# A change to a kernel

A Trainium2 kernel in raw Bass. Each change is traced through the code before it is run; then its result is given, and at the end why.

## The inputs

From the reference program:

~~~python
kernel_name = 'mk_vit_tower_d1_tok_img768_r4_8af5f6'
~~~

The reference program's inputs, by name, type and shape:

~~~text
x: float32 [32, 3, 96, 96]
L0_tok_proj_w: float32 [192, 768]
L0_tok_proj_b: float32 [192]
L0_attn_ww1: float32 [2304, 192]
L0_attn_ww2: float32 [192, 768]
L0_attn_bb2: float32 [192]
L0_attn_sx1: float32 []
L0_attn_zx1: float32 []
L0_attn_sw1: float32 []
L0_attn_zw1: float32 []
L0_attn_sq: float32 []
L0_attn_zq: float32 []
L0_attn_sk: float32 []
L0_attn_zk: float32 []
L0_attn_sa: float32 []
L0_attn_za: float32 []
L0_attn_sv: float32 []
L0_attn_zv: float32 []
L0_attn_sx2: float32 []
L0_attn_zx2: float32 []
L0_attn_sw2: float32 []
L0_attn_zw2: float32 []
L0_ffn_Wg: float32 [192, 4]
L0_ffn_bg: float32 [4]
L0_ffn_W1: float32 [4, 192, 768]
L0_ffn_b1: float32 [4, 768]
L0_ffn_W2: float32 [4, 768, 192]
L0_ffn_b2: float32 [4, 192]
~~~

## The kernel

This version passes the check below. Parts that the changes do not touch are left out, as marked.

~~~python
from contextlib import ExitStack
import concourse.bass as bass
from concourse import mybir
F32 = mybir.dt.float32
BF16 = mybir.dt.bfloat16
F16 = mybir.dt.float16
I16 = mybir.dt.int16
I32 = mybir.dt.int32
U32 = mybir.dt.uint32
ALU = mybir.AluOpType
ACT = mybir.ActivationFunctionType
AX = mybir.AxisListType
P = 128
ROUND = 1.5 * 2.0 ** 23
QMAX = 15.0
EPS = 1e-5
WSCALE = 64.0
YB = 4
NCONST = 3 + 4 + 3 + 4 + 12 + 1 + 12 + 4
X1, W1Q, QQ, KQ, AQ, VQ, X2, W2Q = range(8)
def vit_kernel(nc, patches_d, proj_w_d, proj_b_d, quant_d, ww1_d, ww2_d, bb2_d,
               gate_w_d, gate_b_d, w1_d, b1_d, w2_d, b2_d, out_d):
    _, TT, KE, _ = patches_d.shape
    T = TT * P
    E = proj_w_d.shape[2]
    EC = E // 2
    TAIL = E - P
    NTOK = 36
    IMGS = T // NTOK
    PAIRS = IMGS // 2
    HEADS, DH = 12, 64
    INNER = HEADS * DH
    HB = INNER // P
    _, NEXP, HM = b1_d.shape
    HID = HM * P
    CH = 288
# ... lines 37 to 39 left out
    HT = HEADS * NTOK
    TRI = 3
    TR = TRI * NTOK
    TRIS = HEADS // TRI
    G3 = HEADS // (2 * TRI)
    SG = 2 * TRIS
# ... lines 46 to 53 stand in the diff
    QG, VG = HB // 2, PPC
    with ExitStack() as ctx:
        def sb(name, shape, dt=F32):
            return ctx.enter_context(nc.sbuf_tensor(name, shape, dt))
        def sem(name):
            return ctx.enter_context(nc.semaphore(name))
        def psum(name, shape):
            return ctx.enter_context(nc.psum_tensor(name, shape, F32))
        lin_bank = [psum(f"lin_bank{i}", [P, 2, 512]) for i in range(2)]
# ... lines 63 to 78 stand in the diff
        bb2 = sb("bb2", [P, E])
        quant = sb("quant", [P, 16])
        early = sb("early", [P, 6 * INNER])
        ww1 = early[0:EC].rearrange("p (c n) -> p c n", c=2)
        ww1q = sb("ww1q", [EC, 2, 3 * INNER], BF16)
        ww2 = sb("ww2", [P, HB, E])
        ww2q = sb("ww2q", [P, HB, E], BF16)
        inv = sb("inv", [P, 8])
# ... lines 87 to 90 left out
        sxw, rq, rk, rv, cexp, ro, so, tmp = (fac[:, i:i + 1] for i in range(8))
# ... lines 92 to 94 left out
        before = sb("before", [P, P], BF16)
        ones = sb("ones", [P, P], BF16)
        row = sb("row", [P, TT, ROW])
        row16 = row[:].rearrange("p t n -> p (t n)").bitcast(F16).rearrange("p (t n) -> p t n", t=TT)
        blank = sb("blank", [P, ROW])
        stats = sb("stats", [P, 2, 6])
        mv = sb("mv", [P, TT, 2])
        veps = sb("veps", [P, TT])
        rstd = sb("rstd", [P, TT])
        rscale = sb("rscale", [P, TT])
        nhalf = sb("nhalf", [P, 1])
# ... lines 106 to 120 left out
        den = sb("den", [P, 2, SG])
        rden = sb("rden", [P, 2, SG])
        dif = sb("dif", [P, 2, SG * NTOK])
        ex = sb("ex", [P, 2, SG * NTOK])
        aint = sb("aint", [P, 2, SG * NTOK], I16)
        aq = sb("aq", [P, 2, SG * NTOK], BF16)
        aT = sb("aT", [P, 2, HT], BF16)
# ... lines 128 to 134 stand in the diff
        earlier = sb("earlier", [P, NEXP, NEXP])
        tile_no = sb("tile_no", [P, SLOT_TILES])
        logit = sb("logit", [P, TT, NEXP])
        isbest = sb("isbest", [P, TT, NEXP])
        best = sb("best", [P, TT])
        onehot = sb("onehot", [P, TT + 1, NEXP], BF16)
        ntile = sb("ntile", [P, NEXP], I32)
        first = sb("first", [P, NEXP])
        prod = sb("prod", [P, NEXP, NEXP])
        place = sb("place", [P, TT, NEXP])
# ... lines 145 to 154 left out
        slot_row = sb("slot_row", [P, SLOT_TILES], I32)
        b1 = sb("b1", [P, NEXP, HM])
        b2 = sb("b2", [P, NEXP, E])
        w1 = sb("w1", [P, NEXP, 3, HID], F16)
        w2 = early[:].bitcast(F16).rearrange("p (e m s n) -> p e m s n", e=NEXP, s=2, m=HM)
# ... lines 160 to 170 stand in the diff
        xT = late[:, x0:x0 + 3 * 2 * P].bitcast(F16).rearrange("p (b s n) -> p b s n", b=3, s=4)
        y0 = x0 + 3 * 2 * P
        yo = late[:, y0:y0 + YB * E].rearrange("p (b n) -> p b n", b=YB)
        hres = late[:, y0 + YB * E:y0 + (YB + 2) * E].rearrange("p (b n) -> p b n", b=2)
        g0 = y0 + (YB + 2) * E
        g = late[:, g0:g0 + 2 * HID].rearrange("p (b m n) -> p b m n", b=2, m=HM)
        slots_d = nc.dram_tensor("slots", (SLOTS, ROW), F32).ap()
# ... lines 178 to 182 left out
        w1_in = [sem(f"w1_in{e}") for e in range(NEXP)]
        w2_in = [sem(f"w2_in{e}") for e in range(NEXP)]
        patch_in = [sem(f"patch_in{t}") for t in range(TT)]
        ww1_in = [sem(f"ww1_in{s}") for s in range(3)]
        xs_in = [sem(f"xs_in{j}") for j in range(SLOT_TILES)]
        pool_step, nought_ok, ident_ok, pad_ok, qpad_ok, blank_ok, const_ok, setup, scales_ok, psum_clear = map(sem, (
            "pool_step", "nought_ok", "ident_ok", "pad_ok", "qpad_ok", "blank_ok", "const_ok", "setup", "scales_ok", "psum_clear"))
        w_int, w_quant, emb_ps, h_ok, stat_ok, aggr_ok, var_ok, rstd_ok, rscale_ok, norm_ok, xq_ok = map(sem, (
            "w_int", "w_quant", "emb_ps", "h_ok", "stat_ok", "aggr_ok", "var_ok", "rstd_ok", "rscale_ok",
            "norm_ok", "xq_ok"))
        hb_ok, xqT_ps, xqT_ok = map(sem, ("hb_ok", "xqT_ps", "xqT_ok"))
        lin_ps, lin_int, q_ok, k_ok, v_ok = map(sem, ("lin_ps", "lin_int", "q_ok", "k_ok", "v_ok"))
        s_ps, mx_ok, dif_ok, ex_ok, den_ok, rden_ok, aint_ok, aq_ok = map(sem, (
            "s_ps", "mx_ok", "dif_ok", "ex_ok", "den_ok", "rden_ok", "aint_ok", "aq_ok"))
        aT_ps, aT_ok, o_ps, o_int, o_ok = map(sem, ("aT_ps", "aT_ok", "o_ps", "o_int", "o_ok"))
        pr_ps, h2_ok, xn_ok, xhi_ok, xlo_ok, xnT_ps, xnT_ok, gate_ps = map(sem, (
            "pr_ps", "h2_ok", "xn_ok", "xhi_ok", "xlo_ok", "xnT_ps", "xnT_ok", "gate_ps"))
        whi_ok, wlo_ok, route, onehot_ok, count_ps, logit_ok, slot_ok, slot_row_ok, expert_ok = map(sem, (
# ... lines 201 to 207 stand in the diff
            if i == -0.5:
                return [("v", 0, n) for n in range(VG - 2)]
            out = []
            c, r = divmod(i, PPC)
# ... lines 212 to 221 left out
        def tiles_at(i, delay):
            return [t for t in range(TT) if i - delay == 4 + min(2 * t, PAIRS - 2)]
        lin_no, lin_order = {}, []
# ... lines 225 to 228 left out
        SPLITS = [(1, e, c) for e in range(NEXP) for c in range(2)] + [(2, e, c) for e in range(NEXP) for c in range(2)]
        EARLY = 2 * NEXP
        def split_views(n):
            which, e, c = SPLITS[n]
            if which == 1:
                return w1f[:, e, c], w1[:, e, 2 * c], w1[:, e, 1 + c]
# ... lines 235 to 242 stand in the diff
            if s < 3:
                cols = slice(s * INNER, (s + 1) * INNER)
                return W1Q, ww1[:, c, cols], wint[0:EC, n % 2], ww1q[:, c, cols]
            ms = slice(c * HB // 2, (c + 1) * HB // 2)
# ... lines 247 to 252 left out
        def groups(x):
            return x.rearrange("p (h n) -> p h n", n=NTOK)
        block = ctx.enter_context(nc.Block())
        @block.sync
        def _(sp):
            sp.dma_start(quant[:], quant_d.partition_broadcast(P)).then_inc(quant_in, 16)
# ... lines 259 to 267 left out
            sp.dma_start(ww2[:], ww2_d).then_inc(ww2_in, 16)
            sp.dma_start(gate_w[:], gate_w_d).then_inc(gate_in, 16)
            sp.dma_start(gate_b[:], gate_b_d.partition_broadcast(P)).then_inc(gate_in, 16)
            for e in range(NEXP):
                sp.wait_ge(emb_ps, 2 * e + 2)
                sp.dma_start(w1f[:, e, 0], w1_d[0:P, e]).then_inc(w1_in[e], 16)
                for half in range(2):
                    sp.dma_start(w1f[half * TAIL:(half + 1) * TAIL, e, 1], w1_d[P:E, e]).then_inc(w1_in[e], 16)
            sp.dma_start(b1[:], b1_d).then_inc(b12_in, 16)
            sp.dma_start(b2[:], b2_d.rearrange("e n -> (e n)").partition_broadcast(P)).then_inc(b12_in, 16)
            sp.wait_ge(blank_ok, 2)
            tiles = SLOTS // P // BLANKS
            for b in range(BLANKS):
                sp.dma_start(slots_d[b * tiles * P:(b + 1) * tiles * P, :].rearrange("(j p) n -> p j n", p=P),
                             blank[:].unsqueeze(1).to_broadcast([P, tiles, ROW])).then_inc(blank_out, 16)
# ... lines 283 to 296 stand in the diff
            steps = [0]
            def step(ins):
                steps[0] += 1
                ins.then_inc(pool_step, 1)
                pool.wait_ge(pool_step, steps[0])
            gp.memset(nought[:], 0.0).then_inc(nought_ok, 1)
# ... lines 303 to 305 left out
            gp.tensor_copy(identb[:], ident[:]).then_inc(ident_ok, 1)
            gp.tensor_copy(identh[:], ident[:]).then_inc(ident_ok, 1)
            gp.memset(nhalf[:], -0.5).then_inc(ident_ok, 1)
# ... lines 309 to 335 left out
            for j in range(SLOT_TILES):
                gp.memset(tile_no[:, j:j + 1], float(j)).then_inc(const_ok, 1)
                gp.memset(tile_row[:, j:j + 1], float(j * P - T)).then_inc(const_ok, 1)
            for e in range(NEXP):
                gp.memset(region[:, e:e + 1], float(e * TT)).then_inc(const_ok, 1)
            def scale(t):
                pool.wait_ge(var_ok, TT + t + 1)
                gp.tensor_tensor(rstd[:, t:t + 1], veps[:, t:t + 1], nhalf[:], ALU.pow).then_inc(rstd_ok, 1)
            def scatter(w, t0, t1):
                pool.wait_ge(blank_out, 16 * BLANKS)
                pool.wait_ge(const_ok, NCONST)
                pool.wait_ge(xlo_ok, t1)
                pool.wait_ge(xhi_ok, 2 * t1)
                pool.wait_ge(slot_ok, w + 1)
                for t in range(t0, t1):
# ... lines 351 to 367 stand in the diff
                pool.wait_ge(stored[b], 16 * (SLOT_TILES // YB))
        @block.scalar
        def _(act):
            a = nc.scalar
            def weights(n):
                s, w, wi, _ = weight_views(n)
                if WCH[n][0] < 3:
                    act.wait_ge(ww1_in[WCH[n][0]], 16)
                if 2 <= n < 6:
                    act.wait_ge(w_quant, n - 1)
                a.activation(wi, w, ACT.Copy, scale=inv[0:w.shape[0], s:s + 1]).then_inc(w_int, 1)
# ... lines 379 to 383 left out
            def linear(x):
                kind, c, n = x
                j = lin_no[x]
                bank = lin_bank[j % 2]
                act.wait_ge(lin_ps, j + 1)
                if kind == "v":
# ... lines 390 to 394 left out
                    a.activation(vint[:, p % 2].rearrange("p (s n) -> p s n", s=2), bank[:, :, 0:INNER // 2],
                                 ACT.Copy, scale=rv).then_inc(lin_int, 1)
# ... lines 397 to 399 left out
                if kind == "k":
                    a.activation(kint[:, 2 * n:2 * n + 2], bank[:, :, 0:CH], ACT.Copy, scale=rk).then_inc(lin_int, 1)
                    return
                a.activation(qint[:, :, :, n], bank[:, :, 0:CH].rearrange(
                                 "p g (i n) -> p g i n", n=NTOK), ACT.Copy, scale=rq).then_inc(lin_int, 1)
            def split_high(n):
                if n < EARLY:
                    act.wait_ge(w1_in[SPLITS[n][1]], 48)
                else:
# ... lines 409 to 414 stand in the diff
            pads = xqT[:].rearrange("p c i n -> p (c i n)").bitcast(F32)
            a.copy(pads, nought[0:EC].to_broadcast([EC, pads.shape[1]])).then_inc(pad_ok, 1)
            act.wait_ge(scales_ok, 1)
# ... lines 418 to 426 left out
                linear(x)
            tokens_T(1)
            act.wait_ge(ww2_in, 16)
# ... lines 430 to 441 stand in the diff
                for x in lin_groups(i)[:1]:
# ... lines 443 to 479 stand in the diff
            act.wait_ge(expert_ok, 1)
            experts = load_experts(mybir.EngineType.Activation)
            def slots_T(j):
                act.wait_ge(slotT_ps, j + 1)
                if j >= 3:
                    act.wait_ge(up_ps, (j - 2) * HM)
                bank = slotT_bank[j % 2][:, 0:2 * P].bitcast(F16)
                a.copy(xT[:, j % 3], bank.rearrange("p (s n) -> p s n", s=4)).then_inc(slotT_ok, 1)
# ... lines 488 to 500 left out
        def _(dve):
# ... lines 502 to 526 left out
            def clip(out, x, s, n=P, base=0):
                return d.tensor_scalar(out, x, lo[base:base + n, s:s + 1], hi[base:base + n, s:s + 1],
                                       ALU.max, ALU.min)
# ... lines 530 to 533 left out
            def moments(t, n):
                d.bn_stats(stats[:, n % 2], row[:, t, 0:E]).then_inc(stat_ok, 1)
            def variance(t, n):
                dve.wait_ge(stat_ok, n + 1)
                d.bn_aggr(mv[:, t], stats[:, n % 2]).then_inc(aggr_ok, 1)
            def guard(t, n):
                dve.wait_ge(aggr_ok, n + 1)
                d.tensor_scalar(veps[:, t:t + 1], mv[:, t, 1:2], EPS, None, ALU.add).then_inc(var_ok, 1)
# ... lines 542 to 574 left out
            def split_low(n):
                w, whi, wlo = split_views(n)
                dve.wait_ge(whi_ok, n + 1)
                rows = slice(TAIL if SPLITS[n][0] == 1 and SPLITS[n][2] else 0, P)
                d.scalar_tensor_tensor(wlo[rows], w[rows], WSCALE, whi[rows], ALU.mult, ALU.subtract).then_inc(wlo_ok, 1)
            def row_max(i):
                dve.wait_ge(s_ps, i + 1)
                d.tensor_reduce(mx[0:TR, i % 2], groups(score_bank[0:TR, 0:SG * NTOK]), AX.X, ALU.max).then_inc(mx_ok, 1)
            def less_max(i):
                dve.wait_ge(mx_ok, i + 1)
                if i >= 2:
                    dve.wait_ge(ex_ok, i - 1)
                d.tensor_tensor(groups(dif[0:TR, i % 2]), groups(score_bank[0:TR, 0:SG * NTOK]),
                                mx[0:TR, i % 2].unsqueeze(2).to_broadcast([TR, SG, NTOK]),
                                ALU.subtract).then_inc(dif_ok, 1)
# ... lines 590 to 615 left out
            def rstep(ins):
                routed[0] += 1
                ins.then_inc(route, 1)
                dve.wait_ge(route, routed[0])
            def each_expert(x, n):
                return x.unsqueeze(2).to_broadcast([P, n, NEXP])
            def each_tile(x, n):
                return x.unsqueeze(1).to_broadcast([P, n, NEXP])
            def choose(w):
                t0, t1 = WAVES[w]
                n, ts = t1 - t0, slice(t0, t1)
                if w == 0:
# ... lines 628 to 639 stand in the diff
                rstep(d.tensor_tensor(logit[:, ts], isbest[:, ts], each_tile(prio[:], n), ALU.mult))
                rstep(d.tensor_reduce(best[:, ts], logit[:, ts], AX.X, ALU.max))
# ... lines 642 to 664 stand in the diff
                    token_scale(TT - 1)
                    round_tokens(TT - 1)
                    clip_tokens(TT - 1)
# ... lines 668 to 714 stand in the diff
                    if x[0] != "v":
# ... lines 716 to 733 stand in the diff
                                  ALU.is_ge))
            rstep(d.tensor_reduce(expert_f[:], started[:], AX.X, ALU.add))
            rstep(d.tensor_tensor(start_of[:], started[:], each_tile(first[:], SLOT_TILES), ALU.mult))
            rstep(d.tensor_reduce(first_of[:], start_of[:], AX.X, ALU.max))
# ... lines 738 to 748 stand in the diff
                dve.wait_ge(down_ps, j + 1)
                if j >= YB:
                    dve.wait_ge(stored[j % YB], 16 * (j // YB))
                d.scalar_tensor_tensor(yo[:, j % YB], down_bank[j % 2][:, 0:E], 1.0 / WSCALE, hres[:, j % 2],
                                       ALU.mult, ALU.add).then_inc(y_ok, 1)
            def g_high(j, half):
                ms = slice(half * HM // 2, (half + 1) * HM // 2)
                dve.wait_ge(g_ok, j * HM + ms.stop)
# ... lines 757 to 759 left out
            def g_low(j, half):
                ms = slice(half * HM // 2, (half + 1) * HM // 2)
                dve.wait_ge(ghi_ok, 2 * j + half + 1)
# ... lines 763 to 776 left out
        def _(pe):
            mm = nc.tensor.matmul
# ... lines 779 to 814 left out
            def scores(p):
                c, r = divmod(p, PPC)
                if p == 0:
                    pe.wait_ge(h_ok, 6)
                if r == 0:
                    pe.wait_ge(q_ok, 2 * c + 2)
                    pe.wait_ge(k_ok, c + 1)
                for par in range(2):
                    i = 2 * r + par
                    cols = slice(i * NTOK, (i + 1) * NTOK)
                    for g in range(G3):
                        for tri in range(2):
                            s0 = ((par * G3 + g) * 2 + tri) * NTOK
                            for x in range(2):
                                part = 2 * tri + x
                                q0 = (g * CI + i) * 4 * TR + part * TR
                                last = mm(score_bank[:, s0:s0 + NTOK], q[:, c % 2, q0:q0 + P],
                                          k[:, c % 2, TRI * g + tri + x, cols], start=x == 0, stop=x == 1)
                last.then_inc(s_ps, 1)
            def probs_T(p):
                pe.wait_ge(aq_ok, p + 1)
                if p >= 1:
                    pe.wait_ge(aT_ok, p)
                for t in tiles_at(p, 3):
                    pe.wait_ge(xnT_ok, t + 1)
                pe.wait_ge(xqT_ok, min(max(2, p + 2), CHUNKS))
                dst = probT_bank[:, 0:HT // 2].bitcast(BF16)
                for n in range(TRIS):
                    for par in range(2):
                        sg = par * TRIS + n
                        last = nc.tensor.transpose(dst[64 * par:64 * par + NTOK, n * TR:(n + 1) * TR],
                                                   aq[0:TR, p % 2, sg * NTOK:(sg + 1) * NTOK], identb[0:TR, 0:TR])
                last.then_inc(aT_ps, 1)
            def attend(p):
                pe.wait_ge(aT_ok, p + 1)
                pe.wait_ge(v_ok, p + 1)
                if p == 0:
                    pe.wait_ge(h_ok, TT)
                if p >= 1:
                    pe.wait_ge(o_int, p)
                for m in range(HB):
                    for hp in range(2):
                        for par in range(2):
                            rows = slice(64 * par, 64 * par + NTOK)
                            h = 2 * m + hp
                            last = mm(head_bank[DH * hp:DH * hp + DH, par, m * NTOK:(m + 1) * NTOK],
                                      v[rows, p % VB, h * DH:(h + 1) * DH],
                                      aT[rows, p % 2, h * NTOK:(h + 1) * NTOK], start=True, stop=True)
                last.then_inc(o_ps, 1)
# ... lines 864 to 873 stand in the diff
                for m in range(HB):
                    last = mm(proj_bank[t], oT[:, m, t * P:(t + 1) * P], ww2q[:, m], start=m == 0,
                              stop=m == HB - 1)
                last.then_inc(pr_ps, 1)
            def norm_T(t):
                if 1 <= t < TT - 1:
                    pe.wait_ge(xnT_ok, t)
                pe.wait_ge(xn_ok, t + 1)
                for c in range(2):
                    last = nc.tensor.transpose(xnT_bank[t][0:EC, c * P:(c + 1) * P],
                                               xn[:, t % 2, c * EC:(c + 1) * EC], ident[:])
                last.then_inc(xnT_ps, 1)
# ... lines 886 to 897 stand in the diff
                t0, t1 = WAVES[w]
                end = t1 + (t1 == TT)
# ... lines 900 to 906 stand in the diff
                    mm(bank[:, s:end], ones[:], onehot[:, t:t + 1].to_broadcast([P, end - s, NEXP]), start=False, stop=False)
                mm(bank[:, t0:t1], ones[:],
                   region[:].unsqueeze(1).to_broadcast([P, t1 - t0, NEXP]), start=False, stop=True).then_inc(count_ps, 1)
            pe.wait_ge(proj_in, 16)
            pe.wait_ge(psum_clear, 1)
            for t in range(TT):
# ... lines 913 to 922 left out
                    tokens_T(1)
                if t == 7:
                    scores(0)
# ... lines 926 to 939 stand in the diff
                    pe.wait_ge(aT_ok, i - 1)
# ... lines 941 to 970 stand in the diff
            def up_weights(j, part, m):
                return w1[:, bass.ds(experts[j], 1), part, m * P:(m + 1) * P].rearrange("p e n -> p (e n)")
            def down_weights(j, m):
                return w2[:, bass.ds(experts[j], 1), m].rearrange("p e s n -> p (e s n)")
# ... lines 975 to 979 left out
            def up(j, m):
# ... lines 981 to 983 left out
                for x, (part, piece) in enumerate(PASSES):
                    last = mm(up_bank[n % 4][:, 0:P], up_weights(j, part, m), xT[:, j % 3, piece],
                              start=x == 0, stop=x == len(PASSES) - 1)
                last.then_inc(up_ps, 1)
            def down(j, m, following):
# ... lines 989 to 1001 left out
                last = mm(down_bank[j % 2][:, 0:E], gs[:, j % 2, 1, m], we[:, 0:E], start=False, stop=m == HM - 1)
# ... lines 1003 to 1073 left out
~~~

## The check

Each version is built for the chip and then run in the instruction-level simulator with its race detector on. The run must end, and the outputs must be finite and agree with the reference within bounds. A version can fail by a data race, a semaphore race, a deadlock, NaN or inf, wrong values, a read of memory that it has not written, or a refusal by the build. The simulator fills memory that was never written with NaN and refuses most reads of bytes that still belong to an earlier tile.

## Change 1, to the kernel above

~~~diff
--- before.py
+++ after.py
@@ -46,8 +46,9 @@
     SLOT_TILES = (T + NEXP * (P - 1)) // P
     SLOTS = (NEXP - 1) * T + SLOT_TILES * P
     BLANKS = 3
-    EARLY_GATES = 3
+    GATES_AT = 12
     WAVES = [(0, 5), (5, 7), (7, TT)]
+    FREE_TILES = 5
     IDX = 2 * E + TAIL
     ROW = IDX + 4
     HI, LO = 2 * E, 2 * E + 2 * P
@@ -63,16 +64,15 @@
         score_bank = psum("score_bank", [P, 512])
         probT_bank = psum("probT_bank", [P, 512])
         head_bank = psum("head_bank", [P, 2, 512])
-        proj_bank = [score_bank[:, SG * NTOK:SG * NTOK + E]] * (TT - 1) + [lin_bank[0][:, 0, 0:E]]
+        proj_bank = [score_bank[:, SG * NTOK:SG * NTOK + E]] * (TT - 2) + [lin_bank[0][:, 0, 0:E], head_bank[:, 1, 0:E]]
         xnT_bank = [probT_bank[:, 256:512]] * (TT - 1) + [lin_bank[1][:, 0, 0:256]]
         emb_bank = [head_bank[:, 0], head_bank[:, 1], score_bank[:]] * 2 + [head_bank[:, 0], head_bank[:, 1], head_bank[:, 0]]
         xqT_bank = probT_bank[0:EC].bitcast(BF16)[:, 0:2 * 3 * P].rearrange("p (c n) -> p c n", c=2)
         up_bank = [lin_bank[i // 2][:, i % 2] for i in range(4)]
         slotT_bank = [score_bank[:], probT_bank[:]]
         down_bank = [head_bank[:, 0], head_bank[:, 1]]
-        count_bank = [lin_bank[0][:, half, 0:(TT + 1) * 4].rearrange("p (t e) -> p t e", e=4) for half in (1, 1, 0)]
-        gate_early = score_bank[:, 480:480 + EARLY_GATES * 4].rearrange("p (t e) -> p t e", e=4)
-        gate_late = lin_bank[1][:, 1, 0:TT * 4].rearrange("p (t e) -> p t e", e=4)
+        count_bank = lin_bank[0][:, 1, 0:(TT + 1) * 4].rearrange("p (t e) -> p t e", e=4)
+        gate_bank = lin_bank[1][:, 1, 0:TT * 4].rearrange("p (t e) -> p t e", e=4)
         patches = sb("patches", [P, TT, KE, P])
         proj_w = sb("proj_w", [P, KE, E])
         proj_b = sb("proj_b", [P, E])
@@ -128,7 +128,7 @@
         oint = sb("oint", [P, 2, HB, 4 * NTOK], I16)
         oT = sb("oT", [P, HB, T], BF16)
         xn = sb("xn", [P, 2, E])
-        xnT = sb("xnT", [EC, 2, 2, P])
+        xnT = sb("xnT", [EC, 3, 2, P])
         gate_w = sb("gate_w", [EC, 2, NEXP])
         gate_b = sb("gate_b", [P, NEXP])
         prio = sb("prio", [P, NEXP])
@@ -160,11 +160,10 @@
         warm = sb("warm", [1, 1])
         flat = patches[:].rearrange("p t k n -> p (t k n)")
         w1f = flat[:, 0:NEXP * 2 * HID].rearrange("p (e c n) -> p e c n", e=NEXP, c=2)
-        w2f = flat[:, 0:NEXP * 2 * HID].rearrange("p (e n) -> p e n", e=NEXP)[:, :, 0:HM * E].rearrange(
-            "p e (m n) -> p e m n", m=HM)
-        nx = SLOT_TILES * ROW
-        xs = flat[:, 0:nx].rearrange("p (j n) -> p j n", n=ROW)
-        xs16 = flat[:, 0:nx].bitcast(F16).rearrange("p (j n) -> p j n", n=2 * ROW)
+        w2f = flat[:, 0:NEXP * HM * E].rearrange("p (e m n) -> p e m n", e=NEXP, m=HM)
+        def xs(j):
+            at = NEXP * HM * E + j * ROW if j < FREE_TILES else (j - FREE_TILES) * ROW
+            return flat[:, at:at + ROW]
         late = q[:].rearrange("p b n -> p (b n)").bitcast(F32)
         gs = late[:, 0:2 * HID].bitcast(F16).rearrange("p (b s m n) -> p b s m n", b=2, s=2, m=HM)
         x0 = 2 * HID
@@ -201,7 +200,7 @@
             "whi_ok", "wlo_ok", "route", "onehot_ok", "count_ps", "logit_ok", "slot_ok", "slot_row_ok", "expert_ok"))
         slotT_ps, slotT_ok, up_ps, g_ok, ghi_ok, glo_ok, down_ps, res_ok, y_ok = map(sem, (
             "slotT_ps", "slotT_ok", "up_ps", "g_ok", "ghi_ok", "glo_ok", "down_ps", "res_ok", "y_ok"))
-        STEPS = PAIRS + 7
+        STEPS = PAIRS - 1
         def lin_groups(i):
             if i == -1:
                 return [("q", 0, n) for n in range(QG)] + [("k", 0, n) for n in range(QG)]
@@ -235,8 +234,7 @@
             ms = slice(c * HM // 2, (c + 1) * HM // 2)
             return w2f[:, e, ms], w2[:, e, ms, 0], w2[:, e, ms, 1]
         def splits_at(i):
-            return [n for n in range(len(SPLITS)) if i == (n // 2 if n < EARLY else 7 + n)]
-        CHOOSE_AT, COUNT_AT, PLACE_AT = {17: 0, 20: 1}, {17: 0, 21: 1}, {18: 0, 21: 1}
+            return [n for n in range(len(SPLITS)) if i == (n // 2 if n < EARLY else 3 + n)]
         WCH = [(s, c) for s in range(3) for c in range(2)] + [(3, c) for c in range(2)]
         def weight_views(n):
             s, c = WCH[n]
@@ -283,14 +281,16 @@
             for e in range(NEXP):
                 sp.wait_ge(wlo_ok, 2 * e + 2)
                 sp.dma_start(w2f[:, e], w2_d[:, e]).then_inc(w2_in[e], 16)
-            sp.wait_ge(wlo_ok, len(SPLITS))
+            sp.wait_ge(wlo_ok, EARLY)
             sp.wait_ge(slot_row_ok, 1)
             at = nc.values_load_multi_w_load_instructions(slot_row[0:1, :], engines=[mybir.EngineType.SP], min_val=0,
                                                           max_val=SLOTS - P, skip_runtime_bounds_check_because=(
                                                               "each tile lies in its expert's region or behind it"))[1]
             sp.wait_ge(scattered, 16 * TT)
             for j in range(SLOT_TILES):
-                sp.dma_start(xs[:, j], slots_d[bass.ds(at[j], P), :]).then_inc(xs_in[j], 16)
+                if j == FREE_TILES:
+                    sp.wait_ge(wlo_ok, len(SPLITS))
+                sp.dma_start(xs(j), slots_d[bass.ds(at[j], P), :]).then_inc(xs_in[j], 16)
         @block.gpsimd
         def _(pool):
             gp = nc.gpsimd
@@ -351,17 +351,20 @@
                     gp.indirect_dma_start(out=slots_d, out_offset=bass.IndirectOffsetOnAxis(ap=slot[:, t:t + 1], axis=0),
                                           in_=row[:, t, :], in_offset=None,
                                           bounds_check=SLOTS - 1, oob_is_err=False).then_inc(scattered, 16)
-            for t in range(TT):
+            for t in range(6):
                 scale(t)
-                if t == 6:
-                    scatter(0, 0, 3)
+            scatter(0, 0, 2)
+            scale(6)
+            scatter(0, 2, 3)
+            pool.wait_ge(var_ok, 2 * TT)
+            gp.tensor_tensor(rstd[:, 7:TT], veps[:, 7:TT], nhalf[:].to_broadcast([P, 2]), ALU.pow).then_inc(rstd_ok, 2)
             scatter(0, 3, 5)
             scatter(1, 5, 7)
             scatter(2, 7, TT)
             for j in range(SLOT_TILES):
                 pool.wait_ge(y_ok, j + 1)
                 gp.indirect_dma_start(out=out_d, out_offset=bass.IndirectOffsetOnAxis(
-                                          ap=xs[:, j, IDX:IDX + 1].bitcast(I32), axis=0),
+                                          ap=xs(j)[:, IDX:IDX + 1].bitcast(I32), axis=0),
                                       in_=yo[:, j % YB, :], in_offset=None,
                                       bounds_check=T - 1, oob_is_err=False).then_inc(stored[j % YB], 16)
             for b in range(YB):
@@ -409,6 +412,35 @@
                     act.wait_ge(w2_in[SPLITS[n][1]], 16)
                 w, whi, _ = split_views(n)
                 a.activation(whi, w, ACT.Copy, scale=WSCALE).then_inc(whi_ok, 1)
+            def exponential(p):
+                act.wait_ge(dif_ok, p + 1)
+                if p >= 2:
+                    act.wait_ge(aint_ok, p - 1)
+                a.activation(ex[0:TR, p % 2], dif[0:TR, p % 2], ACT.Exp, scale=cexp[0:TR]).then_inc(ex_ok, 1)
+            def output(p):
+                act.wait_ge(o_ps, p + 1)
+                if p == 0:
+                    act.wait_ge(w_quant, len(WCH))
+                if p >= 4 and p % 2 == 0:
+                    act.wait_ge(o_ok, p // 2 - 1)
+                dst = oint[:, p // 2 % 2, :, (p % 2) * 2 * NTOK:(p % 2 + 1) * 2 * NTOK]
+                a.activation(dst.rearrange("p m (r n) -> p r m n", r=2),
+                             head_bank[:, :, 0:HB * NTOK].rearrange("p r (m n) -> p r m n", m=HB),
+                             ACT.Copy, scale=ro).then_inc(o_int, 1)
+            def norm_high(t):
+                act.wait_ge(xn_ok, t + 1)
+                a.copy(row16[:, t, HI:HI + E], xn[:, t % 2]).then_inc(xhi_ok, 1)
+                a.copy(row16[:, t, HI + E:HI + 2 * P], xn[:, t % 2, P:E]).then_inc(xhi_ok, 1)
+            def probs_T(p):
+                act.wait_ge(aT_ps, p + 1)
+                if p >= 2:
+                    act.wait_ge(o_ps, p - 1)
+                a.copy(aT[:, p % 2], probT_bank[:, 0:HT // 2].bitcast(BF16)).then_inc(aT_ok, 1)
+            def norm_T(t):
+                act.wait_ge(xnT_ps, t + 1)
+                if t >= 3:
+                    act.wait_ge(gate_ps, t - 2)
+                a.copy(xnT[:, t % 3], xnT_bank[t][0:EC].rearrange("p (c n) -> p c n", c=2)).then_inc(xnT_ok, 1)
             act.wait_ge(nought_ok, 1)
             blocks = q[:].rearrange("p b n -> p (b n)").bitcast(F32)
             a.copy(blocks, nought[:].to_broadcast([P, blocks.shape[1]])).then_inc(qpad_ok, 1)
@@ -430,12 +462,7 @@
             weights(6)
             weights(7)
             for i in range(STEPS):
-                if i < PAIRS:
-                    b = i % 2
-                    act.wait_ge(dif_ok, i + 1)
-                    if i >= 2:
-                        act.wait_ge(aint_ok, i - 1)
-                    a.activation(ex[0:TR, b], dif[0:TR, b], ACT.Exp, scale=cexp[0:TR]).then_inc(ex_ok, 1)
+                exponential(i)
                 if i == 0:
                     for x in lin_groups(-0.5):
                         linear(x)
@@ -443,37 +470,37 @@
                     linear(x)
                 if 2 <= i < CHUNKS:
                     tokens_T(i)
-                p = i - 2
-                if 0 <= p < PAIRS:
-                    act.wait_ge(o_ps, p + 1)
-                    if p == 0:
-                        act.wait_ge(w_quant, len(WCH))
-                    if p >= 4 and p % 2 == 0:
-                        act.wait_ge(o_ok, p // 2 - 1)
-                    dst = oint[:, p // 2 % 2, :, (p % 2) * 2 * NTOK:(p % 2 + 1) * 2 * NTOK]
-                    a.activation(dst.rearrange("p m (r n) -> p r m n", r=2),
-                                 head_bank[:, :, 0:HB * NTOK].rearrange("p r (m n) -> p r m n", m=HB),
-                                 ACT.Copy, scale=ro).then_inc(o_int, 1)
+                if i >= 2:
+                    output(i - 2)
                 for x in lin_groups(i)[1:]:
                     linear(x)
                 for t in tiles_at(i, 2):
-                    act.wait_ge(xn_ok, t + 1)
-                    a.copy(row16[:, t, HI:HI + E], xn[:, t % 2]).then_inc(xhi_ok, 1)
-                    a.copy(row16[:, t, HI + E:HI + 2 * P], xn[:, t % 2, P:E]).then_inc(xhi_ok, 1)
-                p = i - 1
-                if 0 <= p < PAIRS:
-                    act.wait_ge(aT_ps, p + 1)
-                    if p >= 2:
-                        act.wait_ge(o_ps, p - 1)
-                    a.copy(aT[:, p % 2], probT_bank[:, 0:HT // 2].bitcast(BF16)).then_inc(aT_ok, 1)
+                    norm_high(t)
+                if i >= 1:
+                    probs_T(i - 1)
                 for t in tiles_at(i, 3):
-                    act.wait_ge(xnT_ps, t + 1)
-                    if t >= 2:
-                        act.wait_ge(gate_ps, t - 1)
-                    a.copy(xnT[:, t % 2], xnT_bank[t][0:EC].rearrange(
-                        "p (c n) -> p c n", c=2)).then_inc(xnT_ok, 1)
+                    norm_T(t)
                 for n in splits_at(i):
                     split_high(n)
+            output(13)
+            exponential(15)
+            norm_T(4)
+            probs_T(14)
+            output(14)
+            probs_T(15)
+            norm_high(5)
+            output(15)
+            norm_T(5)
+            split_high(12)
+            split_high(13)
+            split_high(14)
+            norm_high(6)
+            norm_T(6)
+            split_high(15)
+            norm_T(7)
+            norm_T(8)
+            norm_high(7)
+            norm_high(8)
             act.wait_ge(const_ok, 1)
             a.activation(warm[:], nhalf[0:1], ACT.Gelu)
             act.wait_ge(b12_in, 32)
@@ -628,12 +655,7 @@
                     dve.wait_ge(gate_in, 32)
                     dve.wait_ge(const_ok, NCONST)
                 dve.wait_ge(gate_ps, t1)
-                if w == 0:
-                    rstep(d.tensor_tensor(logit[:, 0:EARLY_GATES], gate_early[:, 0:EARLY_GATES],
-                                          each_tile(gate_b[:], EARLY_GATES), ALU.add))
-                late_ts = slice(max(t0, EARLY_GATES), t1)
-                d.tensor_tensor(logit[:, late_ts], gate_late[:, late_ts],
-                                each_tile(gate_b[:], t1 - late_ts.start), ALU.add).then_inc(logit_ok, 1)
+                d.tensor_tensor(logit[:, ts], gate_bank[:, ts], each_tile(gate_b[:], n), ALU.add).then_inc(logit_ok, 1)
                 dve.wait_ge(logit_ok, w + 1)
                 rstep(d.tensor_reduce(best[:, ts], logit[:, ts], AX.X, ALU.max))
                 rstep(d.tensor_tensor(isbest[:, ts], logit[:, ts], each_expert(best[:, ts], n), ALU.is_equal))
@@ -642,23 +664,58 @@
                 d.tensor_tensor(onehot[:, ts], logit[:, ts], each_expert(best[:, ts], n), ALU.is_equal).then_inc(onehot_ok, 1)
             def place_wave(w):
                 ts = slice(*WAVES[w])
-                counts = count_bank[w]
                 dve.wait_ge(onehot_ok, w + 1)
                 dve.wait_ge(count_ps, w + 1)
-                rstep(d.tensor_tensor(place[:, ts], counts[:, ts], onehot[:, ts], ALU.mult))
+                rstep(d.tensor_tensor(place[:, ts], count_bank[:, ts], onehot[:, ts], ALU.mult))
                 rstep(d.tensor_reduce(slot_f[:, ts], place[:, ts], AX.X, ALU.add))
                 d.tensor_copy(slot[:, ts], slot_f[:, ts]).then_inc(slot_ok, 1)
+            def row_sum(p):
+                dve.wait_ge(ex_ok, p + 1)
+                d.tensor_reduce(den[0:TR, p % 2], groups(ex[0:TR, p % 2]), AX.X, ALU.add).then_inc(den_ok, 1)
+            def inverse(p):
+                dve.wait_ge(den_ok, p + 1)
+                d.reciprocal(rden[0:TR, p % 2], den[0:TR, p % 2]).then_inc(rden_ok, 1)
+            def product(p):
+                dve.wait_ge(rden_ok, p + 1)
+                d.scalar_tensor_tensor(groups(aint[0:TR, p % 2]), groups(ex[0:TR, p % 2]), inv[0:TR, AQ:AQ + 1],
+                                       rden[0:TR, p % 2].unsqueeze(2).to_broadcast([TR, SG, NTOK]),
+                                       ALU.mult, ALU.mult).then_inc(aint_ok, 1)
+            def clip_probs(p):
+                dve.wait_ge(aint_ok, p + 1)
+                if p >= 2:
+                    dve.wait_ge(aT_ps, p - 1)
+                clip(aq[0:TR, p % 2], aint[0:TR, p % 2], AQ, TR).then_inc(aq_ok, 1)
+            def clip_outputs(n):
+                dve.wait_ge(o_int, 2 * n + 2)
+                clip(oT[:, :, n * 4 * NTOK:(n + 1) * 4 * NTOK], oint[:, n % 2], X2).then_inc(o_ok, 1)
+            def project(t):
+                dve.wait_ge(pr_ps, t + 1)
+                dve.wait_ge(hb_ok, t + 1)
+                d.scalar_tensor_tensor(row[:, t, 0:E], proj_bank[t], so, row[:, t, 0:E],
+                                       ALU.mult, ALU.add).then_inc(h2_ok, 1)
+            def row_moments(t):
+                dve.wait_ge(h2_ok, t + 1)
+                moments(t, TT + t)
+            def norm(t):
+                dve.wait_ge(rstd_ok, TT + t + 1)
+                if t >= 2:
+                    dve.wait_ge(xnT_ps, t - 1)
+                    dve.wait_ge(xlo_ok, t - 1)
+                d.tensor_scalar(xn[:, t % 2], row[:, t, 0:E], mv[:, t, 0:1], rstd[:, t:t + 1],
+                                ALU.subtract, ALU.mult).then_inc(xn_ok, 1)
+            def norm_low(t):
+                dve.wait_ge(xhi_ok, 2 * t + 2)
+                d.tensor_tensor(row16[:, t, LO:LO + E], xn[:, t % 2], row16[:, t, HI:HI + E],
+                                ALU.subtract).then_inc(xlo_ok, 1)
             for i in range(STEPS):
-                new, old = 1 <= i < PAIRS, 0 <= i - 1 < PAIRS
+                new, old = i >= 1, i >= 1
                 p = i - 1
-                ob = p % 2
                 for t in tiles_at(i, 1):
                     dve.wait_ge(pr_ps, t + 1)
                 if new:
                     row_max(i)
                 if old:
-                    dve.wait_ge(ex_ok, p + 1)
-                    d.tensor_reduce(den[0:TR, ob], groups(ex[0:TR, ob]), AX.X, ALU.add).then_inc(den_ok, 1)
+                    row_sum(p)
                 if new:
                     less_max(i)
                 if i == 1:
@@ -668,47 +725,27 @@
                     for n in range(TT - 2, len(WCH)):
                         weights(n)
                 for t in tiles_at(i, 1):
-                    dve.wait_ge(hb_ok, t + 1)
-                    d.scalar_tensor_tensor(row[:, t, 0:E], proj_bank[t], so, row[:, t, 0:E],
-                                           ALU.mult, ALU.add).then_inc(h2_ok, 1)
+                    project(t)
                 clipped = clips_of(i - 1) if i else []
                 values = [x for x in clipped if x[0] == "v"]
                 if old:
-                    dve.wait_ge(den_ok, p + 1)
-                    d.reciprocal(rden[0:TR, ob], den[0:TR, ob]).then_inc(rden_ok, 1)
-                n = i - 4
-                if n >= 0 and n % 2 == 0 and n // 2 < PAIRS // 2:
-                    n //= 2
-                    dve.wait_ge(o_int, 2 * n + 2)
-                    clip(oT[:, :, n * 4 * NTOK:(n + 1) * 4 * NTOK], oint[:, n % 2], X2).then_inc(o_ok, 1)
+                    inverse(p)
+                if i >= 4 and i % 2 == 0:
+                    clip_outputs(i // 2 - 2)
                 for x in values[:1]:
                     linear(x)
                 for t in tiles_at(i, 1):
-                    dve.wait_ge(h2_ok, t + 1)
-                    moments(t, TT + t)
+                    row_moments(t)
                 if old:
-                    dve.wait_ge(rden_ok, p + 1)
-                    d.scalar_tensor_tensor(groups(aint[0:TR, ob]), groups(ex[0:TR, ob]), inv[0:TR, AQ:AQ + 1],
-                                           rden[0:TR, ob].unsqueeze(2).to_broadcast([TR, SG, NTOK]),
-                                           ALU.mult, ALU.mult).then_inc(aint_ok, 1)
+                    product(p)
                 for x in values[1:]:
                     linear(x)
                 for t in tiles_at(i, 2):
-                    dve.wait_ge(rstd_ok, TT + t + 1)
-                    if t >= 2:
-                        dve.wait_ge(xnT_ps, t - 1)
-                        dve.wait_ge(xlo_ok, t - 1)
-                    d.tensor_scalar(xn[:, t % 2], row[:, t, 0:E], mv[:, t, 0:1], rstd[:, t:t + 1],
-                                    ALU.subtract, ALU.mult).then_inc(xn_ok, 1)
+                    norm(t)
                 for t in tiles_at(i, 3):
-                    dve.wait_ge(xhi_ok, 2 * t + 2)
-                    d.tensor_tensor(row16[:, t, LO:LO + E], xn[:, t % 2], row16[:, t, HI:HI + E],
-                                    ALU.subtract).then_inc(xlo_ok, 1)
+                    norm_low(t)
                 if old:
-                    dve.wait_ge(aint_ok, p + 1)
-                    if p >= 2:
-                        dve.wait_ge(aT_ps, p - 1)
-                    clip(aq[0:TR, ob], aint[0:TR, ob], AQ, TR).then_inc(aq_ok, 1)
+                    clip_probs(p)
                 for t in tiles_at(i, 1):
                     variance(t, TT + t)
                 for x in clipped:
@@ -716,18 +753,54 @@
                         linear(x)
                 for t in tiles_at(i, 1):
                     guard(t, TT + t)
-                for n in splits_at(i - 1):
-                    split_low(n)
-                if i in CHOOSE_AT:
-                    choose(CHOOSE_AT[i])
-                if i in PLACE_AT:
-                    place_wave(PLACE_AT[i])
-            for n in splits_at(STEPS - 1):
-                split_low(n)
-            LAST = len(WAVES) - 1
-            choose(LAST)
-            place_wave(LAST)
-            rstep(d.tensor_scalar(ntile[:], count_bank[LAST][:, TT], 1.0 / P, (P - 1) / 2 / P, ALU.mult, ALU.add))
+                if i < STEPS - 1:
+                    for n in splits_at(i - 1):
+                        if n < EARLY:
+                            split_low(n)
+            row_max(15)
+            row_sum(14)
+            less_max(15)
+            inverse(14)
+            norm_low(4)
+            product(14)
+            project(5)
+            clip_probs(14)
+            row_moments(5)
+            row_sum(15)
+            variance(5, TT + 5)
+            inverse(15)
+            guard(5, TT + 5)
+            product(15)
+            clip_outputs(6)
+            clip_probs(15)
+            norm(5)
+            choose(0)
+            place_wave(0)
+            clip_outputs(7)
+            norm_low(5)
+            project(6)
+            row_moments(6)
+            variance(6, TT + 6)
+            guard(6, TT + 6)
+            project(7)
+            row_moments(7)
+            variance(7, TT + 7)
+            project(8)
+            norm(6)
+            row_moments(8)
+            variance(8, TT + 8)
+            dve.wait_ge(aggr_ok, 2 * TT)
+            d.tensor_scalar(veps[:, 7:TT], mv[:, 7:TT, 1], EPS, None, ALU.add).then_inc(var_ok, 2)
+            norm_low(6)
+            norm(7)
+            norm(8)
+            choose(1)
+            place_wave(1)
+            norm_low(7)
+            norm_low(8)
+            choose(2)
+            place_wave(2)
+            rstep(d.tensor_scalar(ntile[:], count_bank[:, TT], 1.0 / P, (P - 1) / 2 / P, ALU.mult, ALU.add))
             rstep(d.tensor_tensor(prod[:], earlier[:], each_tile(ntile[:], NEXP), ALU.mult))
             rstep(d.tensor_reduce(first[:], prod[:], AX.X, ALU.add))
             rstep(d.tensor_tensor(started[:], each_expert(tile_no[:], SLOT_TILES), each_tile(first[:], SLOT_TILES),
@@ -738,11 +811,13 @@
             rstep(d.scalar_tensor_tensor(at_row[:], expert_f[:], float(T), tile_row[:], ALU.mult, ALU.add))
             d.scalar_tensor_tensor(slot_row[:], first_of[:], -float(P), at_row[:], ALU.mult, ALU.add).then_inc(slot_row_ok, 1)
             d.tensor_scalar(expert[:], expert_f[:], -1.0, None, ALU.add).then_inc(expert_ok, 1)
+            for n in range(EARLY, len(SPLITS)):
+                split_low(n)
             dve.wait_ge(expert_ok, 1)
             experts = load_experts(mybir.EngineType.DVE)
             dve.wait_ge(b12_in, 32)
             def residual(j):
-                d.tensor_tensor(hres[:, j % 2], xs[:, j, 0:E],
+                d.tensor_tensor(hres[:, j % 2], xs(j)[:, 0:E],
                                 b2[:, bass.ds(experts[j], 1), :].rearrange("p e n -> p (e n)"), ALU.add).then_inc(res_ok, 1)
             def finish(j):
                 dve.wait_ge(res_ok, j + 1)
@@ -864,10 +939,8 @@
             def project(t):
                 if 1 <= t < TT - 1:
                     pe.wait_ge(h2_ok, t)
-                if t == TT - 1:
+                if t >= TT - 2:
                     pe.wait_ge(lin_int, len(lin_order))
-                if t == TT - 2:
-                    pe.wait_ge(logit_ok, 1)
                 pe.wait_ge(dif_ok, min(5 + 2 * t, PAIRS))
                 pe.wait_ge(o_ok, -(-(t + 1) * P // (4 * NTOK)))
                 pe.wait_ge(w_quant, len(WCH))
@@ -886,12 +959,12 @@
             def gate(t):
                 pe.wait_ge(xnT_ok, t + 1)
                 pe.wait_ge(gate_in, 32)
-                bank = gate_early if t < EARLY_GATES else gate_late
+                pe.wait_ge(lin_int, len(lin_order))
                 for w, (t0, t1) in enumerate(WAVES):
                     if w and t0 <= t < t1:
                         pe.wait_ge(logit_ok, w)
                 for c in range(2):
-                    last = mm(bank[:, t], xnT[:, t % 2, c], gate_w[:, c],
+                    last = mm(gate_bank[:, t], xnT[:, t % 3, c], gate_w[:, c],
                               start=c == 0, stop=c == 1)
                 last.then_inc(gate_ps, 1)
             def count(w):
@@ -900,7 +973,9 @@
                 pe.wait_ge(onehot_ok, w + 1)
                 pe.wait_ge(const_ok, NCONST)
                 pe.wait_ge(lin_int, len(lin_order))
-                bank = count_bank[w]
+                if w:
+                    pe.wait_ge(slot_ok, w)
+                bank = count_bank
                 mm(bank[:, t0:end], before[:], onehot[:, t0:end], start=True, stop=False)
                 for t in range(end - 1):
                     s = max(t0, t + 1)
@@ -926,14 +1001,10 @@
             for x in lin_groups(-0.5):
                 linear(x)
             for i in range(STEPS):
-                if i + 1 < PAIRS:
-                    pe.wait_ge(dif_ok, i + 1)
-                    for t in tiles_at(i, 1):
-                        pe.wait_ge(h2_ok, t + 1)
-                    for t in tiles_at(i, 5):
-                        if t < EARLY_GATES:
-                            gate(t)
-                    scores(i + 1)
+                pe.wait_ge(dif_ok, i + 1)
+                for t in tiles_at(i, 1):
+                    pe.wait_ge(h2_ok, t + 1)
+                scores(i + 1)
                 for x in lin_groups(i)[:1]:
                     linear(x)
                 if 2 <= i < CHUNKS:
@@ -941,30 +1012,53 @@
                     tokens_T(i)
                 for t in tiles_at(i, 0):
                     project(t)
-                if 0 <= i - 2 < PAIRS:
+                if i >= 2:
                     attend(i - 2)
                 for x in lin_groups(i)[1:]:
                     linear(x)
                 for t in tiles_at(i, 3):
-                    pe.wait_ge(aT_ok, min(i - 1, PAIRS))
+                    pe.wait_ge(aT_ok, i - 1)
                     norm_T(t)
-                if 0 <= i - 1 < PAIRS:
+                if i >= 1:
                     probs_T(i - 1)
                 for t in tiles_at(i, 4):
-                    if t >= EARLY_GATES:
-                        pe.wait_ge(lin_int, len(lin_order))
+                    if i > GATES_AT:
                         gate(t)
-                if i in COUNT_AT:
-                    count(COUNT_AT[i])
-            count(len(WAVES) - 1)
-            def pieces(x, j):
-                return [x[:, j, HI:HI + P], x[:, j, LO:LO + P], x[:, j, HI + P:HI + 2 * P], x[:, j, LO + P:LO + 2 * P]]
+                if i == GATES_AT:
+                    for t in range((GATES_AT - 8) // 2 + 1):
+                        gate(t)
+            attend(13)
+            pe.wait_ge(aT_ok, 14)
+            norm_T(4)
+            pe.wait_ge(xnT_ok, 5)
+            probs_T(14)
+            gate(4)
+            attend(14)
+            probs_T(15)
+            attend(15)
+            pe.wait_ge(aT_ok, 16)
+            norm_T(5)
+            count(0)
+            project(6)
+            project(7)
+            project(8)
+            gate(5)
+            norm_T(6)
+            gate(6)
+            count(1)
+            norm_T(7)
+            norm_T(8)
+            gate(7)
+            gate(8)
+            count(2)
+            def pieces(x):
+                return [x[:, HI:HI + P], x[:, LO:LO + P], x[:, HI + P:HI + 2 * P], x[:, LO + P:LO + 2 * P]]
             def slots_T(j):
                 pe.wait_ge(xs_in[j], 16)
                 if j >= 2:
                     pe.wait_ge(slotT_ok, j - 1)
                 out = slotT_bank[j % 2][:, 0:2 * P].bitcast(F16).rearrange("p (s n) -> p s n", s=4)
-                for s, x in enumerate(pieces(xs16, j)):
+                for s, x in enumerate(pieces(xs(j).bitcast(F16))):
                     last = nc.tensor.transpose(out[:, s], x, identh[:])
                 last.then_inc(slotT_ps, 1)
             PASSES = [(0, 0), (0, 1), (1, 0), (2, 2), (2, 3)]
~~~

### Trace

1. Hunks in order.
 - Constants: `EARLY_GATES` goes; `GATES_AT = 12` and `FREE_TILES = 5` arrive.
 - PSUM: `proj_bank[7]` is `lin_bank[0]` bank 0 and `proj_bank[8]` is `head_bank[:, 1]`. There is one `count_bank` (`lin_bank[0][:, 1]`) and one `gate_bank` (`lin_bank[1][:, 1]`).
 - `xnT` has three buffers. `w2f` is packed, and `xs(j)` is a function over `flat`.
 - `STEPS = PAIRS - 1`. `splits_at` moves, and the CHOOSE/COUNT/PLACE tables go.
 - SP: the wait before `xs` is split at j = 5.
 - Pool: the scales are reordered, and tiles 7 and 8 share one `pow` with an increment of 2.
 - ACT, DVE, PE: loop bodies become helpers, and the last steps are written out by hand.

2. Numbers. `WAVES`, the nine-entry bank lists and NTOK = 36 fit TT = 9, T = 1152, PAIRS = 16, E = 192, STEPS = 15 (i = 0..14). `tiles_at(i, d)` gives t when i − d = 4 + min(2t, 14). Within the loop, delay 0 covers t = 0..5 (i = 4..14), delays 1 and 2 cover t = 0..4, and delays 3 and 4 cover t = 0..3. The tails must supply the rest.

3. `xs` memory. ROW = 2·192 + 64 + 4 = 452; SLOT_TILES = 1660 // 128 = 12. With KE = 6 and HID = 768, `flat` holds 6912 words, `w1f` 6144 and `w2f` 4608. `xs(4)` ends at 4608 + 5·452 = 6868, in bounds; `xs(11)` ends at 3164, inside `w2f`. Is `w1f` still read under `xs(0)`? `sp.wait_ge(wlo_ok, EARLY)` closes that, and `sp.wait_ge(wlo_ok, len(SPLITS))` at j = 5 closes the `w2f` part. Packed `w2f[e]` ends at 1152(e+1), at or below 1536(e+1), so `wlo_ok >= 2e + 2` frees what it covers.

4. Does the early `xs_in` drop an implied wait for `w2`? The low splits are issued on DVE before `load_experts`, hence before the `g_low` that feeds `down`; `split_low` itself waits `whi_ok`. The waits in `down` are left out, so this rests on DVE order.

5. Gates at i = 12 wait `lin_int >= len(lin_order)`. If a linear group were placed at i = 13 this would hang. The body of `lin_groups` is left out, so nothing printed shows one.

6. `xnT` reuse: ACT `norm_T(3)` at i = 13 waits `gate_ps >= 1`, and PE issued gates 0..2 at i = 12. `norm_T(8)` waits `gate_ps >= 6`, met after `gate(5)`. No cycle.

7. Count and gate banks. `count(1)` waits `slot_ok >= 1` after DVE's reads of wave 0; `gate(5)` waits `logit_ok >= 1`; `gate(7)` waits 2. `project(7)` writes bank 0 of `lin_bank[0]`, apart from `count_bank` in bank 1. `project(8)` into `head_bank[:, 1]` needs ACT's `output(15)` finished: it waits `o_ok >= 8`, given by `clip_outputs(7)`, which waits `o_int >= 16`. Closed.

8. Deadlock over the tail. DVE `choose(0)` needs `gate_ps` 5, which PE `gate(4)` gives before `attend(14)`. `place_wave(0)` needs `count(0)`, which follows `norm_T(5)` and so `norm(5)`, earlier on DVE. `project(6)` on PE needs `o_ok` 7 from `clip_outputs(6)`, earlier; `project(7)` needs `o_ok` 8 from `clip_outputs(7)` and `h2_ok` 7 from DVE `project(6)`, which needs only `pr_ps` 7. ACT's `norm_high(6)` needs `norm(6)`, reachable. Pool: `scale(5)` precedes `scatter(0, 0, 2)`, whose `slot_ok` 1 does not depend on `scale(6)`. The joint `pow` waits `var_ok >= 18`, and its +2 serves `norm(7)` and `norm(8)`. No cycle is visible.

9. `probT_bank` in the tail: `norm_T(4)` follows `aT_ok >= 14`, `probs_T(14)` follows `xnT_ok >= 5`, and `norm_T(5)` follows `aT_ok >= 16`. These columns are disjoint (0:216 against 256:512), yet ordered, so whole-bank order is what the code keeps.

10. `score_bank` in the tail. Scores use columns 0:288 and `proj_bank[0..6]` uses 288:480 of the same bank. In the loop DVE opens a step with `for t in tiles_at(i, 1): dve.wait_ge(pr_ps, t + 1)` before `row_max(i)`. A middle trip: `project(2)` on PE at i = 8 comes after `scores(9)`, and DVE at i = 9 waits `pr_ps >= 3` before `row_max(9)`. For i = 15 the old loop did the same with t = 5: `pr_ps >= 6`. The hand-written tail starts with a bare `row_max(15)`, whose only wait is `dve.wait_ge(s_ps, i + 1)`, that is 16.

11. Is that wait supplied otherwise? PE at i = 14 issues `scores(15)` (s_ps = 16), then `project(5)`, which waits `h2_ok >= 5`, `dif_ok >= 15` and `o_ok >= 6`. `dif_ok` 15 is `less_max(14)`, not 15, so PE does not wait for DVE's reads of scores 15. `o_ok` 6 comes from `clip_outputs(5)` inside DVE's step 14. After it DVE runs `product(13)`, `norm(4)` (`xnT_ps >= 3`), `clip_probs(13)` (`aT_ps >= 12`), then `row_max(15)`. `aT_ps` 12 is PE's `probs_T(11)` at i = 12, before `project(5)`. `less_max(15)` adds `mx_ok` and `ex_ok >= 14`, neither of which follows `project(5)`. The first `pr_ps >= 6` wait is in DVE `project(5)`, after both reads.

12. So TensorE's write of `score_bank[:, 288:480]` and VectorE's reads of `score_bank[0:108, 0:288]` share a bank and quadrants with nothing between them. The Trainium skill's PSUM page says a TensorE write and a VectorE access in one bank × quadrant collide even at disjoint columns. In time the matmuls may well end first, since DVE has several instructions to run after `clip_outputs(5)`, but that is likelihood, not order.

13. Weighing. Memory, buffers, counts and the wait graph hold as far as printed; the placement of the last linear group is unseen. The one fault traced is the lost `pr_ps >= 6` wait before `row_max(15)`, an unordered PSUM bank access. The forecast is a data race, with some chance of passing if the check judges bank conflicts by actual timing.

Verdict before the run: it fails with a data race (chance of passing: 33 in 100).

### Result

The version failed with a data race.

~~~text
PsumBankConflict: PSUM bank conflict (core 0): DVE READ(score_bank) and the earlier PE WRITE(score_bank) both use PSUM bank 4, partitions 0-31, and nothing orders them: the earlier instruction is PE instruction #936 and engine DVE is only synchronized with PE instructions through #930.
Prior Instruction I-3560 :  PE Matmult out=[dt.float32@score_bank_set+288:[[512, 128], [1, 192]]] in=[dt.bfloat16@ww2q_set+960:[[1152, 128], [1, 192]], dt.bfloat16@oT_set+6400:[[6912, 128], [1, 128]]] start_tensor_calc=False stop_tensor_calc=True tile_size=(128, 128) tile_position=(0, 0)  update:S[pr_ps]++1
Current Instruction I-1945 : DVE TensorReduce wait:S[s_ps]>=16 out=[dt.float32@mx_set+8:[[16, 108], [1, 8]]] in=[dt.float32@score_bank_set:[[512, 108], [36, 8], [1, 36]]] op=AluOpType.max axis=AxisListType.X  update:S[mx_ok]++1
~~~

## Trying a fix

Steps 10 to 12 found this. PE #936 is the last matmul of `project(5)` at `score_bank` column 288; the DVE read is `row_max(15)`, which waits only `s_ps` 16 and is synchronized through PE #930. The repair below supplies `pr_ps >= 6` before that read.

~~~diff
--- before.py
+++ after.py
@@ -758,4 +758,5 @@
                         if n < EARLY:
                             split_low(n)
+            dve.wait_ge(pr_ps, 6)
             row_max(15)
             row_sum(14)
~~~

The sixth `pr_ps` increment comes from the last matmul of `project(5)`, so both reads of scores 15 follow it; `project(6)` already waits `dif_ok` 16. No cycle arises: `project(5)` needs `h2_ok` 5, `dif_ok` 15 and `o_ok` 6, all issued earlier on DVE. The other tail banks traced have their waits. The remaining risk is a second fault that the first hid, in left-out lines or the split sweep moved behind `expert_ok`. Chance of passing: 85 in 100.

The patched version passed the check.

The run confirms that the order supplied by the wait clears the reported conflict, and that no other fault shows in the simulator; the patched version was not run on a chip. The patch cures the fault. It gives up only the overlap of `project(5)` with `row_max(15)` and the DVE work queued behind it, which the passing kernel did not have either. A wait for `dif_ok` 16 in PE's `project(5)` would likely serve too; it was not run.

## Why change 1 failed

By the Trainium skill's PSUM page, the rule goes by bank × quadrant, so disjoint columns do not help. Before the change, DVE's loop also covered i = 15, where `tiles_at(15, 1)` gives t = 5 and its opening wait came ahead of `row_max(15)`. On a chip, accesses that overlapped would raise `PSUM_COLLISION`, with mostly wrong data read; whether they overlap there was not run.

The trace in hindsight. The trace's forecast was right, and steps 10 to 12 decided it; the recount agrees.

Step 8 is false in "which needs only `pr_ps` 7": DVE's `project(6)` also runs `dve.wait_ge(hb_ok, t + 1)`, so it needs `hb_ok` 7 as well. Step 1 is wrong for PE in "loop bodies become helpers": PE's loop already called helpers such as `scores` and `project`, and there the change edits their waits and the loop and adds the tail.

Step 12's remark that the matmuls "may well end first" is a guess about timing, which no run measured. Steps 4 and 5 rested on left-out lines (`down`, `lin_groups`). The patched version's pass settles, for the simulator, the doubts about hangs and reuse in steps 3 to 9, since it keeps all of those lines.

To carry over. When a loop is shortened and its last trips are written out by hand, list each wait the loop would have made for the peeled index, including waits that guard a PSUM bank shared by disjoint columns, and find in the tail, for each one, that wait or another order that covers the same accesses.
